# A change to a kernel

A Trainium2 kernel in raw Bass. Each change is traced through the code before it is run; then its result is given, and at the end why.

## The inputs

The reference program's inputs, by name, type and shape:

~~~text
x: float32 [32, 32, 256]
ctx_1024: float32 [32, 257, 256]
mask_1x1xSxS2_ik1: int32 [1, 1, 32, 257]
L0_xattn_wq: float32 [256, 256]
L0_xattn_bq: float32 [256]
L0_xattn_wk: float32 [256, 256]
L0_xattn_bk: float32 [256]
L0_xattn_wv: float32 [256, 256]
L0_xattn_bv: float32 [256]
L0_xattn_wo: float32 [256, 256]
L0_xattn_bo: float32 [256]
L0_attn_Wq: float32 [256, 256]
L0_attn_Wk: float32 [256, 256]
L0_attn_Wv: float32 [256, 256]
L0_attn_norm_w: float32 [8, 32]
L0_attn_Wo: float32 [256, 256]
L0_attn_bo: float32 [256]
L0_attn_diff_weight: float32 []
L0_ffn_router_w: float32 [8, 256]
L0_ffn_gate_w: float32 [8, 256, 512]
L0_ffn_gate_b: float32 [8, 512]
L0_ffn_up_w: float32 [8, 256, 512]
L0_ffn_up_b: float32 [8, 512]
L0_ffn_down_w: float32 [8, 512, 256]
L0_ffn_down_b: float32 [8, 256]
~~~

## The kernel

This version passes the check below. Parts that the changes do not touch are left out, as marked.

~~~python
from contextlib import ExitStack
import concourse.bass as bass
from concourse import mybir
ALU = mybir.AluOpType
ACT = mybir.ActivationFunctionType
AX = mybir.AxisListType
F32 = mybir.dt.float32
I32 = mybir.dt.int32
U32 = mybir.dt.uint32
P = 128
D = 256
DC = D // P
B = 32
S = 32
K = 257
KM = 256
KT = KM // P
H = 16
HD = D // H
GH = P // S
G = H // GH
HH = H // DC
T = B * S // P
BT = P // S
# ... lines 25 to 27 left out
TOK = B * S
# ... lines 29 to 35 left out
EW = (2 * DC * F + FT * D)
LATE = 2
NCH = TOK // 512
MASKED = 10000.0
BIG = 3.0e38
# ... lines 41 to 47 stand in the diff
    def __call__(self, ins):
        self.n += 1
        ins.then_inc(self.sem, 1)
        self.eng.wait_ge(self.sem, self.base + self.n)
def tile_loop(eng, steps, per_tile, body):
    body(0, True, False, False)
    body(1, True, True, False)
    before = steps.n
    with eng.Fori(2, T) as t:
        steps.base, steps.n = (t - 2) * per_tile + before, 0
        body(t, True, True, True)
        assert steps.n == per_tile, (steps.sem, steps.n)
# ... lines 60 to 62 left out
def perceiver_program(nc, x, ctxT, ctx_tailT, mask, wqT, wkT, wvT, columns, woT, bo,
# ... lines 64 to 66 left out
    with ExitStack() as ctx:
        def sb(name, shape, dt=F32):
            return ctx.enter_context(nc.sbuf_tensor(name, shape, dt))
        def sem(name):
            return ctx.enter_context(nc.semaphore(name))
        bank = [ctx.enter_context(nc.psum_tensor(f"bank{i}", [P, 512], F32)) for i in range(8)]
        ident = sb("ident", [P, P])
        ones_col = sb("ones_col", [P, 1])
        ones_rows = sb("ones_rows", [S, P])
# ... lines 76 to 82 stand in the diff
        wq, wk, wv, wo = (sb(n, [P, DC, D]) for n in ("wq", "wk", "wv", "wo"))
        sq, sk, sv, so = (sb(n, [P, DC, D]) for n in ("sq", "sk", "sv", "so"))
        wr = sb("wr", [P, DC, E])
        cols = sb("cols", [P, 4, DC])
# ... lines 87 to 104 left out
        def cut(shape, limit=LATE * EW):
            size = 1
            for n in shape:
                size *= n
            part = arena[:, taken[0]:taken[0] + size]
            taken[0] += size
            assert taken[0] <= limit, (taken[0], limit)
            if len(shape) == 1:
                return part
            names = "abc"[:len(shape)]
            sizes = {n: k for n, k in zip(names, shape)}
            return part.rearrange(f"p ({' '.join(names)}) -> p {' '.join(names)}", **sizes)
# ... lines 117 to 123 stand in the diff
        work = sb("work", [P, G * K + 2 * G * K + DC * KT * 2 * P])
        at = [0]
# ... lines 126 to 130 left out
        p_exp = [piece(G * K).rearrange("p (g k) -> p g k", g=G) for j in range(2)]
        pT = [piece(KT * 2 * P).rearrange("p (k n) -> p k n", k=KT) for c in range(DC)]
# ... lines 133 to 136 left out
        u_rows = piece(F)
        silu = piece(F).rearrange("p (f k) -> p f k", f=FT)
# ... lines 139 to 159 stand in the diff
        stats = sb("stats", [P, 6])
        mv = sb("mv", [P, 2])
# ... lines 162 to 202 left out
        before = sb("before", [P, P])
# ... lines 204 to 231 left out
        table = sb("table", [P, 3, NB], I32)
        ids_i = sb("ids", [P, NB, 2], I32)
# ... lines 234 to 244 stand in the diff
        last_xn2_stored, last_y0_stored, last_slots_stored = (
            sem(n) for n in ("last_xn2_stored", "last_y0_stored", "last_slots_stored"))
        pool_steps, dve_steps, act_steps = sem("pool_steps"), sem("dve_steps"), sem("act_steps")
        consts_ready, var0_ready, rstd0_ready, xn0_ready = (
# ... lines 249 to 262 stand in the diff
            sem(n) for n in ("qk1_ps", "qk1_evac", "q1_bd_ready", "v1_ps", "v1_evac", "s1_ps"))
        s1_ready, exp1_done, attT_ready, o1_ps, o1_evac, y1_ps, ms_ready, rms_ready = (
            sem(n) for n in ("s1_ready", "exp1_done", "attT_ready", "o1_ps", "o1_evac", "y1_ps", "ms_ready", "rms_ready"))
        var2_ready, rstd2_ready, xn2_ready, x2T_ps, x2T_evac, lg_ps, lg_evac = (
            sem(n) for n in ("var2_ready", "rstd2_ready", "xn2_ready", "x2T_ps", "x2T_evac", "lg_ps", "lg_evac"))
        lg_centred, lg_exp, chosen_ready, gates_ready, rank_ps, gT_ready, slots_ready, seed_ps, y0_ready = (
            sem(n) for n in ("lg_centred", "lg_exp", "chosen_ready", "gates_ready", "rank_ps", "gT_ready",
                             "slots_ready", "seed_ps", "y0_ready"))
        q1_bd_half_ready = sem("q1_bd_half_ready")
        p1_fac_ready, att_ready = sem("p1_fac_ready"), sem("att_ready")
        zeros_ready, count_ps, table_ready = (sem(n) for n in ("zeros_ready", "count_ps", "table_ready"))
        get_ready, add_ready = sem("get_ready"), sem("add_ready")
        xgT_ps, xgT_evac, gate_ps, gate_evac, up_ps, up_evac = (
            sem(n) for n in ("xgT_ps", "xgT_evac", "gate_ps", "gate_evac", "up_ps", "up_evac"))
        gT_ps, uT_ps, silu_done, h_ready, down_ps = (
            sem(n) for n in ("gT_ps", "uT_ps", "silu_done", "h_ready", "down_ps"))
# ... lines 279 to 281 left out
        def halves(w):
            return w.rearrange("(c p) n -> p c n", p=P)
        @block.sync
        def _(sp):
            sp.dma_start(x_all[:, :, :], x.rearrange("(t p) d -> p t d", p=P)).then_inc(x_in, 16)
            sp.dma_start(cols[:, :, :], columns).then_inc(small_in, 16)
            sp.dma_start(bo_b[:, :], bo.partition_broadcast(P)).then_inc(small_in, 16)
            sp.dma_start(sbo_b[:, :], sbo.partition_broadcast(P)).then_inc(small_in, 16)
            sp.dma_start(dw[:, :], diff_weight.partition_broadcast(P)).then_inc(small_in, 16)
# ... lines 291 to 298 stand in the diff
                sp.dma_start(ctx_b[j][:, :, :],
                             ctxT.rearrange("(c p) (t j) k -> p c t j k", p=P, j=BT)[:, :, t, j, 0:KM]
                             ).then_inc(ctx_in[j], 16)
            load_context(0, 0)
            sp.dma_start(wo[:, :, :], halves(woT)).then_inc(wo_in, 16)
            for j in range(1, BT):
                load_context(0, j)
            for dst, src in ((sq, sqT), (sk, skT), (sv, svT), (so, soT), (wr, routerT)):
                sp.dma_start(dst[:, :, :], halves(src)).then_inc(self_in, 16)
# ... lines 308 to 312 left out
            sp.dma_start(expert_x[TOK:TOK + P, :], zeros[:, :]).then_inc(pads_in, 16)
            sp.dma_start(out[TOK:TOK + P, :], zeros[:, :]).then_inc(pads_in, 16)
# ... lines 315 to 328 stand in the diff
                    sp.dma_start(arena[:, bass.ds(at_e + k * DC * F, DC * F)].rearrange("p (c f) -> p c f", c=n),
                                 src.rearrange("e (c p) f -> p e c f", p=P)[:, bass.ds(e, 1), :, :].squeeze(1)
                                 ).then_inc(signal, 16)
            def body(s):
                fixed = isinstance(s, int)
                for j in range(BT):
# ... lines 335 to 344 stand in the diff
                                     ).then_inc(last_xn2_stored if fixed and s - 3 >= TA else xn2_stored, 16)
                if not fixed or s >= 3:
                    sp.wait_ge(y0_ready, s - 2)
                    sp.dma_start(out[bass.ds((s - 3) * P, P), :], y0[:, :]
                                 ).then_inc(last_y0_stored if fixed and s - 3 >= TA else y0_stored, 16)
# ... lines 350 to 359 left out
            def load_ids(first, after):
                with sp.Fori(first, after) as n:
                    row = sp.value_load(table[0:1, 2, bass.ds(n, 1)], min_val=0, max_val=SLOTS - P)
                    sp.dma_start(ids_i[:, bass.ds(n, 1), :].squeeze(1), slots[bass.ds(row, P), :]).then_inc(ids_in, 16)
                    sp.wait_ge(ids_in, 16 * (n + 1))
                    settle(sp)
            sp.wait_ge(o_ps, B)
# ... lines 367 to 378 left out
        def _(pool):
# ... lines 380 to 411 left out
            g.tensor_tensor(rstd0[:, :], rstd0[:, :], neg_half[:, :], ALU.pow).then_inc(rstd0_ready, 1)
            pool.wait_ge(xn0_ready, T)
# ... lines 414 to 429 stand in the diff
                g.indirect_dma_start(
                    out=xg, out_offset=None, in_=expert_x,
                    in_offset=bass.IndirectOffsetOnAxis(ap=get_i[:, 0:1], axis=0)).then_inc(rows_in, 16)
            def add(n):
                pool.wait_ge(add_ready, n + 1)
                settle(pool)
                g.indirect_dma_start(
# ... lines 437 to 447 stand in the diff
                                         p1_fac[:, :].unsqueeze(2).to_broadcast([P, H, S]), ALU.mult))
                    p1_v = s1[:, :, :].rearrange("p (h i) k -> p h i k", i=2)
                    g.tensor_tensor(att[:, :, :], p1_v[:, :, 0, :], p1_v[:, :, 1, :], ALU.add).then_inc(att_ready, 1)
                if last:
                    gather(2)
# ... lines 453 to 459 stand in the diff
                    settle(pool)
                    g.tensor_scalar(rms[:, :], rms[:, :], one_m_dw[:, 0:1], None, ALU.mult).then_inc(rms_ready, 1)
                    pool.wait_ge(var2_ready, t - 1)
                    settle(pool)
# ... lines 464 to 470 stand in the diff
                    step(g.tensor_scalar(rstd[:, :], mv[:, 1:2], LN_EPS, None, ALU.add))
                    g.tensor_tensor(rstd[:, :], rstd[:, :], neg_half[:, 0:1], ALU.pow).then_inc(rstd1_ready, 1)
                if attend:
                    pool.wait_ge(qk1_evac, t)
                    q4 = qk1[:, 0, :, :].rearrange("p c (b q) -> p c b q", b=BT)
                    for c in range(1 if before_last else DC):
                        ins = g.tensor_tensor(
                            q1_bd[:, c, :, :, :],
                            q4[:, c, :, :].unsqueeze(2).to_broadcast([P, BT, HH, S]),
# ... lines 480 to 486 stand in the diff
                        pool.wait_ge(xn2_stored, 16 * TA)
# ... lines 488 to 513 left out
        def _(pe):
            step = Steps(pe, None)
            mm = nc.tensor.matmul
            pe.wait_ge(consts_ready, 1)
            pe.wait_ge(valid_diag_ready, 1)
            mm(bank[7][:, 0:S], ones_rows[:, :], valid_diag[:, :], start=True, stop=True).then_inc(valid_ps, 1)
# ... lines 520 to 525 left out
            pe.wait_ge(wq_in, 16)
            for n in range(NCH):
# ... lines 528 to 530 left out
                for oc in range(DC):
                    for c in range(DC):
# ... lines 533 to 549 stand in the diff
                ins = mm(bank[3][:, 0:D], cols[:, 2, c:c + 1].to_broadcast([P, P]), wo[:, c, :],
                         start=(c == 0), stop=(c == DC - 1))
            ins.then_inc(bias_ps, 1)
            pe.wait_ge(tails_evac, 1)
            def first(t, n=0):
                return isinstance(t, int) and t <= n
            def project(t, j):
# ... lines 557 to 571 left out
                for kt in range(KT):
                    for c in range(DC):
                        ins = mm(bank[1][:, kt * D:(kt + 1) * D], ctx_b[j][:, c, kt * P:(kt + 1) * P], wv[:, c, :],
                                 start=(c == 0), stop=(c == DC - 1))
                ins.then_inc(v_ps, 1)
            def scores(t, j, c):
# ... lines 578 to 584 stand in the diff
                    pe.wait_ge(batch_ready, b + 1)
                for g in (2 * c, 2 * c + 1):
                    if not (isinstance(b, int) and b == 0 and g < 2):
                        pe.wait_ge(s_masked, 4 * b + g - 1)
# ... lines 589 to 595 stand in the diff
                b = t * BT + j
# ... lines 597 to 607 stand in the diff
                    for g in range(2):
                        ins = nc.tensor.transpose(bank[4 + c][:, kt * 2 * P + g * P:kt * 2 * P + (g + 1) * P],
                                                  p_exp[j % 2][:, 2 * c + g, kt * P:(kt + 1) * P], ident[:, :])
                ins.then_inc(pT_ps, 1)
            def weigh(t, j):
# ... lines 613 to 639 stand in the diff
                return {T: bank[6], T + 1: bank[7]}.get(t, bank[1]) if isinstance(t, int) else bank[1]
            def count_choices(to):
                mm(to[:, 0:E], ones_sq[:, :], chosen_sum[:, :], start=True, stop=True).then_inc(count_ps, 1)
            def block_rows(n):
                pe.wait_ge(rows_in, 16 * (n + 1))
                if not first(n):
# ... lines 646 to 713 left out
            def close_rank(t):
# ... lines 715 to 717 left out
                if not first(t, 2):
                    pe.wait_ge(slots_ready, t - 2)
                mm(aside[:, 0:E], before[:, :], chosen[:, :], start=True, stop=False)
                mm(aside[:, 0:E], ones_sq[:, :], chosen_sum[:, :], start=False, stop=True)
                nc.tensor.transpose(aside[0:E, P:2 * P], gates[:, :], ident[:, :]).then_inc(rank_ps, 1)
            def close_seed(t):
# ... lines 724 to 733 stand in the diff
            def attend_qk(t):
                if first(t, 1):
                    pe.wait_ge(self_in, 16 * 8)
                pe.wait_ge(x1T_evac, t)
                for n, w in enumerate((sq, sk)):
                    for oc in range(DC):
# ... lines 740 to 758 left out
            def body(t, cross, attend, close):
                before_last, last = (isinstance(t, int) and t == n for n in (T, T + 1))
                for j in range(BT):
                    pt, pj = (t, j - 1) if j else (t - 1, BT - 1)
                    has_prev = cross if j else (not first(t) and (cross or attend))
# ... lines 764 to 771 left out
                    if before_last and j == 0:
                        pe.wait_ge(slots_ready, TA)
                        pe.wait_ge(k_evac, B)
# ... lines 775 to 797 left out
                    if last and j == 2:
# ... lines 799 to 804 stand in the diff
                        pe.wait_ge(o_evac, B)
# ... lines 806 to 830 left out
        def _(act):
            a = nc.scalar
            for i in range(T // 2):
                act.wait_ge(xT0_ps, 2 * i + 2)
# ... lines 835 to 840 stand in the diff
            def block_gate(n, follow=True):
                act.wait_ge(gate_ps, n + 1)
                a.copy(g_rows, bank[0][:, :]).then_inc(gate_evac, 1)
# ... lines 844 to 858 left out
            def body(t, cross, attend, close):
                misc = bank[7]
                before_last, last = (isinstance(t, int) and t == n for n in (T, T + 1))
                turned, aside = (bk[:, 0:D].rearrange("p (c k) -> p c k", c=DC) for bk in (
                    misc, bank[6] if before_last else misc if last else bank[1]))
                for j in range(BT):
                    b = t * BT + j
# ... lines 866 to 871 stand in the diff
                                               bias=cols[:, 1, oc:oc + 1])
# ... lines 873 to 876 left out
                    if cross:
                        act.wait_ge(v_ps, b + 1)
                        a.copy(v[i][:, :, :], bank[1][:, :].rearrange("p (k d) -> p k d", k=KT)).then_inc(v_evac, 1)
                    if has_prev:
                        act.wait_ge(pT_ps, 2 * b - 1)
                        a.copy(pT[0][:, :, :], bank[4][:, :].rearrange("p (k n) -> p k n", k=KT)).then_inc(pT0_evac, 1)
                    if j == 2 and attend:
                        act.wait_ge(x1T_ps, t)
                        a.copy(xn1T[:, :, :], turned).then_inc(x1T_evac, 1)
                    for g in range(G):
# ... lines 887 to 893 stand in the diff
                            act.wait_ge(x2T_ps, t - 1)
                            a.copy(xn2T[:, :, :], aside).then_inc(x2T_evac, 1)
                        if g == 1 and j == 2 and attend:
                            act.wait_ge(qk1_ps, t)
                            a.activation(qk1[:, :, :, :], misc[:, :].rearrange("p (n c k) -> p n c k", n=2, c=DC),
# ... lines 899 to 904 left out
                        if g == 1 and j == 0 and close:
                            act.wait_ge(o1_ps, t - 1)
                            a.copy(o1T[:, :, :], aside).then_inc(o1_evac, 1)
                            a.activation(o1_sq[:, :, :], aside, ACT.Square).then_inc(o1_evac, 1)
                        if g == 3 and j == 2 and attend:
                            act.wait_ge(v1_ps, t)
                            a.copy(v1[:, :], misc[:, 0:D]).then_inc(v1_evac, 1)
# ... lines 912 to 931 left out
        def _(dve):
# ... lines 933 to 935 left out
            dve.wait_ge(x_in, 16)
# ... lines 937 to 939 left out
            w.tensor_copy(block_no[:, :], block_i[:, :])
# ... lines 941 to 950 stand in the diff
            step(w.tensor_reduce(all_masked[:, :], masked[:, :], AX.X, ALU.min))
            step(w.tensor_scalar(row_valid[:, :], all_masked[:, :], -1.0, 1.0, ALU.mult, ALU.add))
            dve.wait_ge(consts_ready, 1)
            w.tensor_scalar(valid_diag[:, :], ident[0:S, 0:S], row_valid[0:S, 0:1], None, ALU.mult
                            ).then_inc(valid_diag_ready, 1)
            dve.wait_ge(rstd0_ready, 1)
            for t in range(T):
                w.tensor_scalar(xn_all[:, t, :], x_all[:, t, :], mv0[:, t, 0:1], rstd0[:, t:t + 1],
                                ALU.subtract, ALU.mult).then_inc(xn0_ready, 1)
            w.tensor_reduce(parity[:, :], head_mask[:, :].rearrange("p (a b) -> p b a", b=2), AX.X, ALU.add)
            dve.wait_ge(valid_ps, 1)
            w.tensor_scalar(q_factor[:, :], bank[7][:, 0:S], -QSCALE, None, ALU.mult).then_inc(q_factor_ready, 1)
            dve.wait_ge(q_factor_ready, 1)
            dve.wait_ge(small_in, 16 * 4)
            for n in range(NCH):
                for oc in range(DC):
                    dve.wait_ge(q0_ps, 2 * n + oc + 1)
                    w.scalar_tensor_tensor(
                        qT[:, oc, n * 512:(n + 1) * 512].rearrange("p (b q) -> p b q", q=S),
                        bank[4 + 2 * n + oc][:, :].rearrange("p (b q) -> p b q", q=S), cols[:, 0, oc:oc + 1],
                        q_factor[:, :].unsqueeze(1).to_broadcast([P, 512 // S, S]), ALU.add, ALU.mult
                        ).then_inc(q0_evac, 1)
# ... lines 973 to 986 stand in the diff
            w.tensor_scalar(sign[:, 1:2], dw[:, :], -1.0, None, ALU.mult)
            step(w.tensor_scalar(one_m_dw[:, :], dw[:, :], -1.0, 1.0, ALU.mult, ALU.add))
            w.tensor_scalar(sbo_s[:, :], sbo_b[:, :], one_m_dw[:, 0:1], None, ALU.mult)
# ... lines 990 to 993 left out
            def mask_scores(t, j, g):
                b = t * BT + j
                dve.wait_ge(s_ps, 4 * b + g + 1)
                if not (isinstance(b, int) and b == 0):
                    dve.wait_ge(exp_done, 4 * (b - 1) + g + 1)
                settle(dve)
# ... lines 1000 to 1013 stand in the diff
                settle(dve)
                w.bn_aggr(m[:, :], st[:, :]).then_inc(ready, 1)
            def make_table(first, after):
                blocks = after - first
                step(w.tensor_tensor(nblocks_t[:, :, :], nblocks[:, :].unsqueeze(1).to_broadcast([P, E, E]),
# ... lines 1019 to 1054 left out
            def get(n):
# ... lines 1056 to 1058 left out
                w.tensor_copy(get_i[:, :], ids_i[:, bass.ds(n, 1), 0]).then_inc(get_ready, 1)
# ... lines 1060 to 1085 left out
            def body(t, cross, attend, close):
                misc = bank[7]
                before_last, last = (isinstance(t, int) and t == n for n in (T, T + 1))
                aside = bank[6] if before_last else misc if last else bank[1]
                for j in range(BT):
# ... lines 1091 to 1096 stand in the diff
                        step(w.reciprocal(p1_inv[:, :], p1_sum[:, :]))
                        w.tensor_tensor(p1_fac[:, :].rearrange("p (h i) -> p h i", i=2),
                                        p1_inv[:, :].rearrange("p (h i) -> p h i", i=2),
                                        sign[:, :].unsqueeze(1).to_broadcast([P, H // 2, 2]), ALU.mult
# ... lines 1101 to 1103 left out
                    if j == 3 and close:
# ... lines 1105 to 1108 left out
                        step(w.scalar_tensor_tensor(gate_den[:, :], lg_sum[:, :], 1e-9, chosen_e[:, :],
                                                    ALU.mult, ALU.add))
                        step(w.reciprocal(gate_inv[:, :], gate_den[:, :]))
                        w.tensor_scalar(gates[:, :], lg_m[:, :], gate_inv[:, 0:1], None, ALU.mult
                                        ).then_inc(gates_ready, 1)
                    if cross:
# ... lines 1115 to 1122 stand in the diff
                    if j == 0 and close:
                        dve.wait_ge(att_ready, t - 1)
# ... lines 1125 to 1161 left out
                    if j == 1 and attend:
                        dve.wait_ge(y_ps, t)
                        if isinstance(t, int) and t == 1:
                            dve.wait_ge(xb_ready, 1)
# ... lines 1166 to 1179 left out
                    if j == 3 and attend:
                        dve.wait_ge(s1_ps, t)
                        step(w.transpose(s1[:, :, :].rearrange("p h k -> p (h k)"), misc[:, :]))
                        step(w.tensor_reduce(s1_max[:, :], s1[:, :, :], AX.X, ALU.max))
# ... lines 1184 to 1191 stand in the diff
                        dve.wait_ge(lg_ps, t - 1)
                        w.tensor_copy(lg[:, :], aside[:, 0:E]).then_inc(lg_evac, 1)
                    if has_prev:
# ... lines 1195 to 1205 stand in the diff
                                        ).then_inc(xn1_ready, 1)
                    if j == 1 and close:
# ... lines 1208 to 1261 left out
    ins = {
        "x": a["x"].reshape(TOK, D),
        "ctxT": ctx.transpose(2, 0, 1),
        "ctx_tailT": ctx[:, KM, :].T,
        "mask": a["mask_1x1xSxS2_ik1"].reshape(S, K),
        "wqT": a["L0_xattn_wq"].T, "wkT": a["L0_xattn_wk"].T, "wvT": a["L0_xattn_wv"].T,
# ... lines 1268 to 1286 left out
    args.append(nc.dram_tensor("v_tail_d", (G * B, D), F32, kind="Internal").ap())
# ... lines 1288 to 1293 left out
~~~

## The check

Each version is built for the chip and then run in the instruction-level simulator with its race detector on. The run must end, and the outputs must be finite and agree with the reference within bounds. A version can fail by a data race, a semaphore race, a deadlock, NaN or inf, wrong values, a read of memory that it has not written, or a refusal by the build. The simulator fills memory that was never written with NaN and refuses most reads of bytes that still belong to an earlier tile.

## Change 1, to the kernel above

~~~diff
--- before.py
+++ after.py
@@ -41,7 +41,7 @@
 LN_EPS = 1e-5
 RMS_EPS = 1.1920928955078125e-07
 QSCALE = HD ** -0.5
-POOL_STEPS, DVE_STEPS = 4, 33
+POOL_STEPS, DVE_STEPS = 4, 27
 class Steps:
     def __init__(self, eng, sem):
         self.eng, self.sem, self.n, self.base = eng, sem, 0, 0
@@ -76,7 +76,6 @@
         head_mask = sb("head_mask", [P, HH])
         parity = sb("parity", [P, 2])
         expert_from = sb("expert_from", [P, E])
-        group_mask = sb("group_mask", [P, D])
         neg_half = sb("neg_half", [P, T])
         same_query = sb("same_query", [P, S])
         head_dims = sb("head_dims", [P, GH * HD])
@@ -117,7 +116,7 @@
         ctx_b = [cut([DC, KM]) for _ in range(BT)]
         kT = [cut([DC, K]) for _ in range(2)]
         v = [cut([KT, D]) for _ in range(2)]
-        q_bd = [cut([DC, 2, S]) for _ in range(2)]
+        q_bd = [cut([DC, 2, S]) for _ in range(BT)]
         taken[0] = E * EW - 2 * T * D
         xn_all = cut([T, D], E * EW)
         xnT_all = cut([DC, TOK], E * EW)
@@ -139,21 +138,20 @@
         hT = piece(F).rearrange("p (f k) -> p f k", f=FT)
         y_rows = piece(D)
         x_all = sb("x_all", [P, T, D])
-        qT = sb("qT", [P, DC, TOK])
+        qT = sb("qT", [P, DC, TOK + P])
         stats0 = sb("stats0", [P, T, 6])
         mv0 = sb("mv0", [P, T, 2])
         rstd0 = sb("rstd0", [P, T])
-        ctx_tail = sb("ctx_tail", [P, DC, G, B])
+        ctx_tail = sb("ctx_tail", [P, DC, B])
         k_tail = sb("k_tail", [P, DC, B])
-        v_tail_m = sb("v_tail_m", [P, D])
-        v_end = [sb(f"v_end{j}", [G, D]) for j in range(BT)]
+        v_tail = sb("v_tail", [P, DC, B])
         s_min = sb("s_min", [P, G])
         p_sum = [sb(f"p_sum{i}", [P, G]) for i in range(2)]
-        p_inv = sb("p_inv", [P, G])
-        inv_q = [sb(f"inv_q{i}", [P, G, S]) for i in range(2)]
-        p_end = sb("p_end", [G, P])
+        p_inv = [sb(f"p_inv{i}", [P, G]) for i in range(2)]
+        spread = sb("spread", [P, G, 2, BT, S])
         o_even = sb("o_even", [P, DC, S])
-        o_both = sb("o_both", [P, DC, S])
+        o_raw = sb("o_raw", [P, DC, P])
+        o_sum = sb("o_sum", [P, DC, P])
         oT = sb("oT", [P, DC, P])
         x1 = sb("x1", [P, D])
         x1b = sb("x1b", [P, D])
@@ -234,11 +232,10 @@
         ids = ids_i[:, :, :].bitcast(F32)
         get_i = sb("get_i", [P, 1], I32)
         add_i = sb("add_i", [P, 1], I32)
-        x_in, small_in, wq_in, wkv_in, wo_in, self_in, tail_in, vtail_in = (
-            sem(n) for n in ("x_in", "small_in", "wq_in", "wkv_in", "wo_in", "self_in", "tail_in", "vtail_in"))
+        x_in, small_in, wq_in, wkv_in, wo_in, self_in, tail_in = (
+            sem(n) for n in ("x_in", "small_in", "wq_in", "wkv_in", "wo_in", "self_in", "tail_in"))
         mask_in = sem("mask_in")
         ctx_in = [sem(f"ctx_in{j}") for j in range(BT)]
-        vend_in = [sem(f"vend_in{j}") for j in range(BT)]
         experts_in, late_in, empty_in, pads_in, xn2_stored, y0_stored, slots_stored, ids_in, rows_in, rows_added = (
             sem(n) for n in ("experts_in", "late_in", "empty_in", "pads_in", "xn2_stored", "y0_stored",
                              "slots_stored", "ids_in", "rows_in", "rows_added"))
@@ -249,14 +246,15 @@
             sem(n) for n in ("consts_ready", "var0_ready", "rstd0_ready", "xn0_ready"))
         xT0_ps, xT0_evac, q0_ps, q0_evac, valid_diag_ready, valid_ps, q_factor_ready = (
             sem(n) for n in ("xT0_ps", "xT0_evac", "q0_ps", "q0_evac", "valid_diag_ready", "valid_ps", "q_factor_ready"))
-        ktail_ps, tails_evac, vtail_ps, xb_ready = (
-            sem(n) for n in ("ktail_ps", "tails_evac", "vtail_ps", "xb_ready"))
+        tails_ps, tails_evac, xb_ready = (sem(n) for n in ("tails_ps", "tails_evac", "xb_ready"))
         k_ps, k_evac, v_ps, v_evac, batch_ready = (
             sem(n) for n in ("k_ps", "k_evac", "v_ps", "v_evac", "batch_ready"))
         s_ps, s_masked, exp_done, inv_ready = (sem(n) for n in ("s_ps", "s_masked", "exp_done", "inv_ready"))
         bias_ps, bias_ready = sem("bias_ps"), sem("bias_ready")
-        pT_ps, pT0_evac, pT1_evac, end_ps, end_evac, o_ps, o_evac = (
-            sem(n) for n in ("pT_ps", "pT0_evac", "pT1_evac", "end_ps", "end_evac", "o_ps", "o_evac"))
+        head_dims_ready = sem("head_dims_ready")
+        pT_ps, pT0_evac, pT1_evac, o_ps, o_evac = (
+            sem(n) for n in ("pT_ps", "pT0_evac", "pT1_evac", "o_ps", "o_evac"))
+        spread_ready, spread_ps, oT_ready = (sem(n) for n in ("spread_ready", "spread_ps", "oT_ready"))
         y_ps, var1_ready, rstd1_ready, xn1_ready, x1T_ps, x1T_evac = (
             sem(n) for n in ("y_ps", "var1_ready", "rstd1_ready", "xn1_ready", "x1T_ps", "x1T_evac"))
         qk1_ps, qk1_evac, q1_bd_ready, v1_ps, v1_evac, s1_ps = (
@@ -291,8 +289,7 @@
             for h in range(GH):
                 sp.dma_start(mask_i[h * S:(h + 1) * S, :], mask).then_inc(mask_in, 16)
             sp.dma_start(wq[:, :, :], halves(wqT)).then_inc(wq_in, 16)
-            for g in range(G):
-                sp.dma_start(ctx_tail[:, :, g, :], halves(ctx_tailT)).then_inc(tail_in, 16)
+            sp.dma_start(ctx_tail[:, :, :], halves(ctx_tailT)).then_inc(tail_in, 16)
             sp.dma_start(wk[:, :, :], halves(wkT)).then_inc(wkv_in, 16)
             sp.dma_start(wv[:, :, :], halves(wvT)).then_inc(wkv_in, 16)
             def load_context(t, j):
@@ -315,14 +312,6 @@
             for t in range(TA, T):
                 sp.dma_start(expert_x[t * P:(t + 1) * P, :], zeros[:, :]).then_inc(pads_in, 16)
                 sp.dma_start(out[t * P:(t + 1) * P, :], zeros[:, :]).then_inc(pads_in, 16)
-            sp.wait_ge(tails_evac, 2)
-            sp.dma_start(v_tail_d, v_tail_m[:, :]).then_inc(vtail_in, 16)
-            sp.wait_ge(vtail_in, 16)
-            def load_tail(b, j):
-                sp.dma_start(v_end[j][:, :], v_tail_d.rearrange("(g b) d -> g b d", b=B)[:, bass.ds(b, 1), :]
-                             .squeeze(1)).then_inc(vend_in[j], 16)
-            for j in range(BT - 1):
-                load_tail(j, j)
             def load_expert(e, signal):
                 at_e = (E - 1 - e) * EW
                 for k, (src, n) in enumerate(((gate_w, DC), (up_w, DC), (down_w, FT))):
@@ -335,10 +324,6 @@
                     if not fixed or s < T:
                         sp.wait_ge(v_ps, (s - 1) * BT + j + 1)
                         load_context(s, j)
-                    if not fixed or s < T or (s == T and j == 0):
-                        if not (fixed and s == 1 and j == 0):
-                            sp.wait_ge(o_ps, (s - 1) * BT + j)
-                        load_tail(s * BT + j - 1, (j - 1) % BT)
                     if j == 1 and (not fixed or s >= 3):
                         sp.wait_ge(xn2_ready, s - 2)
                         sp.dma_start(expert_x[bass.ds((s - 3) * P, P), :], xn2[:, :]
@@ -414,16 +399,25 @@
             pool.wait_ge(bias_ready, 1)
             g.tensor_tensor(x_all[:, :, :], x_all[:, :, :],
                             bo_b[:, :].unsqueeze(1).to_broadcast([P, T, D]), ALU.add).then_inc(xb_ready, 1)
-            def prepare_batch(t, j):
-                i = j % 2
+            def prepare(b, slot):
+                g.tensor_tensor(
+                    q_bd[slot][:, :, :, :],
+                    qT[:, :, bass.ds(b * S, S)].unsqueeze(2).to_broadcast([P, DC, 2, S]),
+                    parity[:, :].unsqueeze(1).unsqueeze(3).to_broadcast([P, DC, 2, S]), ALU.mult).then_inc(batch_ready, 1)
+            def prepare_ahead(t, j):
                 b = t * BT + j
-                if not isinstance(t, int) or b >= 2:
-                    pool.wait_ge(o_ps, b - 1)
-                g.tensor_tensor(
-                    q_bd[i][:, :, :, :],
-                    qT[:, :, bass.ds(b * S, S)].unsqueeze(2).to_broadcast([P, DC, 2, S]),
-                    parity[:, :].unsqueeze(1).unsqueeze(3).to_broadcast([P, DC, 2, S]), ALU.mult)
-                g.tensor_copy(kT[i][:, :, KM:K], k_tail[:, :, bass.ds(b, 1)]).then_inc(batch_ready, 1)
+                if not (isinstance(b, int) and b == 0):
+                    pool.wait_ge(s_ps, 4 * b)
+                prepare(b + BT - 1, (j - 1) % BT)
+            def spread_batch(t, j):
+                pool.wait_ge(inv_ready, t * BT + j + 1)
+                if j == 0 and not (isinstance(t, int) and t == 0):
+                    pool.wait_ge(spread_ps, t)
+                every_query = same_query[:, :].unsqueeze(1).to_broadcast([P, G, S])
+                g.tensor_tensor(spread[:, :, 0, j, :], every_query,
+                                p_inv[j % 2][:, :].unsqueeze(2).to_broadcast([P, G, S]), ALU.mult)
+                g.tensor_tensor(spread[:, :, 1, j, :], every_query,
+                                p_exp[j % 2][:, :, KM:K].to_broadcast([P, G, S]), ALU.mult).then_inc(spread_ready, 1)
             def gather(n):
                 pool.wait_ge(get_ready, n + 1)
                 settle(pool)
@@ -437,11 +431,15 @@
                     out=out, out_offset=bass.IndirectOffsetOnAxis(ap=add_i[:, 0:1], axis=0),
                     in_=y_rows, in_offset=None, compute_op=ALU.add).then_inc(rows_added, 16)
             pool.wait_ge(q0_evac, 2 * NCH)
-            pool.wait_ge(tails_evac, 2)
+            pool.wait_ge(head_dims_ready, 1)
+            for b in range(BT - 1):
+                prepare(b, b)
             def body(t, cross, attend, close):
                 before_last, last = (isinstance(t, int) and t == n for n in (T, T + 1))
+                if attend:
+                    spread_batch(t - 1, BT - 1)
                 if cross:
-                    prepare_batch(t, 0)
+                    prepare_ahead(t, 0)
                 if close:
                     pool.wait_ge(p1_fac_ready, t - 1)
                     step(g.tensor_tensor(s1[:, :, :], s1[:, :, :],
@@ -453,7 +451,8 @@
                     add(0)
                     gather(3)
                 if cross:
-                    prepare_batch(t, 1)
+                    spread_batch(t, 0)
+                    prepare_ahead(t, 1)
                 if close:
                     pool.wait_ge(ms_ready, t - 1)
                     step(g.tensor_tensor(rms[:, :], ms[:, :], neg_half[:, 0:1], ALU.pow))
@@ -464,7 +463,8 @@
                     step(g.tensor_scalar(rstd2[:, :], mv2[:, 1:2], LN_EPS, None, ALU.add))
                     g.tensor_tensor(rstd2[:, :], rstd2[:, :], neg_half[:, 0:1], ALU.pow).then_inc(rstd2_ready, 1)
                 if cross:
-                    prepare_batch(t, 2)
+                    spread_batch(t, 1)
+                    prepare_ahead(t, 2)
                 if attend:
                     pool.wait_ge(var1_ready, t)
                     settle(pool)
@@ -480,7 +480,8 @@
                             head_mask[:, :].unsqueeze(1).unsqueeze(3).to_broadcast([P, BT, HH, S]), ALU.mult)
                     ins.then_inc(q1_bd_ready, 1)
                 if cross:
-                    prepare_batch(t, 3)
+                    spread_batch(t, 2)
+                    prepare_ahead(t, 3)
                 if close:
                     if before_last:
                         pool.wait_ge(pads_in, 32 * (1 + T - TA))
@@ -533,17 +534,17 @@
                         ins = mm(bank[4 + 2 * n + oc][:, :], wq[:, c, oc * P:(oc + 1) * P],
                                  xnT_all[:, c, n * 512:(n + 1) * 512], start=(c == 0), stop=(c == DC - 1))
                     ins.then_inc(q0_ps, 1)
-            pe.wait_ge(tail_in, 16 * G)
+            pe.wait_ge(tail_in, 16)
             pe.wait_ge(wkv_in, 32)
             for oc in range(DC):
                 for c in range(DC):
-                    ins = mm(bank[1][:, oc * B:(oc + 1) * B], wk[:, c, oc * P:(oc + 1) * P], ctx_tail[:, c, 0, :],
+                    ins = mm(bank[1][:, oc * B:(oc + 1) * B], wk[:, c, oc * P:(oc + 1) * P], ctx_tail[:, c, :],
                              start=(c == 0), stop=(c == DC - 1))
-            ins.then_inc(ktail_ps, 1)
-            for c in range(DC):
-                ins = mm(bank[2][:, 0:D], ctx_tail[:, c, :, :].rearrange("p g b -> p (g b)"), wv[:, c, :],
-                         start=(c == 0), stop=(c == DC - 1))
-            ins.then_inc(vtail_ps, 1)
+            for oc in range(DC):
+                for c in range(DC):
+                    ins = mm(bank[1][:, (DC + oc) * B:(DC + oc + 1) * B], wv[:, c, oc * P:(oc + 1) * P], ctx_tail[:, c, :],
+                             start=(c == 0), stop=(c == DC - 1))
+            ins.then_inc(tails_ps, 1)
             pe.wait_ge(wo_in, 16)
             pe.wait_ge(small_in, 16 * 4)
             for c in range(DC):
@@ -578,7 +579,6 @@
                 b = t * BT + j
                 i = j % 2
                 if first(b):
-                    pe.wait_ge(tails_evac, 2)
                     pe.wait_ge(bias_ready, 1)
                 if c == 0:
                     pe.wait_ge(k_evac, b + 1)
@@ -589,7 +589,7 @@
                     for half in range(2):
                         at_q, at_s = 64 * (g % 2) + 32 * half, 64 * half
                         ins = mm(bank[2 + g % 2][at_s:at_s + 64, 0:K],
-                                 q_bd[i][at_q:at_q + 32, c, :, :].rearrange("p h q -> p (h q)"),
+                                 q_bd[j][at_q:at_q + 32, c, :, :].rearrange("p h q -> p (h q)"),
                                  kT[i][at_q:at_q + 32, c, :], start=True, stop=True)
                     ins.then_inc(s_ps, 1)
             def turn(t, j, c):
@@ -597,11 +597,6 @@
                 pe.wait_ge(exp_done, 4 * b + 2 * c + 2)
                 if first(b):
                     pe.wait_ge(q0_evac, 2 * NCH)
-                if c == 1:
-                    if not first(b):
-                        pe.wait_ge(o_evac, b)
-                    nc.tensor.transpose(bank[6][0:G, P:2 * P], p_exp[j % 2][:, :, KM:K].squeeze(2),
-                                        ident[:, :]).then_inc(end_ps, 1)
                 if not first(b):
                     pe.wait_ge(pT0_evac if c == 0 else pT1_evac, b)
                 for kt in range(KT):
@@ -613,27 +608,17 @@
                 b = t * BT + j
                 pe.wait_ge(v_evac, b + 1)
                 pe.wait_ge(pT0_evac, b + 1)
-                pe.wait_ge(end_evac, b + 1)
-                pe.wait_ge(vend_in[j], 16 * (t + 1))
-                pe.wait_ge(inv_ready, b + 1)
-                for g in range(G):
-                    at_o = 64 * (g % 2)
-                    mm(bank[6][at_o:at_o + 64, 2 * P + (g // 2) * S:2 * P + (g // 2 + 1) * S], head_dims[:, :],
-                       inv_q[j % 2][:, g, :], start=True, stop=True)
+                if not first(b):
+                    pe.wait_ge(o_evac, b)
                 for c in range(DC):
                     if c == 1:
                         pe.wait_ge(pT1_evac, b + 1)
                         settle(pe)
-                    for kt in range(KT + 1):
+                    for kt in range(KT):
                         for r in range(4):
-                            o = bank[6][32 * r:32 * r + 32, c * 64:(c + 1) * 64]
                             d0 = c * P + 32 * r
-                            if kt < KT:
-                                ins = mm(o, v[j % 2][:, kt, d0:d0 + 32], pT[c][:, kt, 64 * r:64 * r + 64],
-                                         start=(kt == 0), stop=False)
-                            else:
-                                ins = mm(o, v_end[j][:, d0:d0 + 32], p_end[:, (64 * r) % P:(64 * r) % P + 64],
-                                         start=False, stop=True)
+                            ins = mm(bank[6][32 * r:32 * r + 32, c * 64:(c + 1) * 64], v[j % 2][:, kt, d0:d0 + 32],
+                                     pT[c][:, kt, 64 * r:64 * r + 64], start=(kt == 0), stop=(kt == KT - 1))
                 ins.then_inc(o_ps, 1)
             misc = bank[7]
             def place(t):
@@ -724,10 +709,17 @@
                 aside = place(t)
                 pe.wait_ge(gT_ready, t - 1)
                 mm(aside[:, 0:D], gatesT[:, :], bd_r[:, :], start=True, stop=True).then_inc(seed_ps, 1)
-            def attend_project(t):
-                pe.wait_ge(o_evac, BT * t)
+            def attend_spread(t):
+                pe.wait_ge(spread_ready, BT * t)
                 if not first(t, 1):
                     pe.wait_ge(s1_ready, t - 1)
+                for g in range(G):
+                    c, half = divmod(g, 2)
+                    ins = mm(misc[64 * half:64 * half + 64, c * 2 * P:(c + 1) * 2 * P], head_dims[:, :],
+                             spread[:, g, :, :, :].rearrange("p n b q -> p (n b q)"), start=True, stop=True)
+                ins.then_inc(spread_ps, 1)
+            def attend_project(t):
+                pe.wait_ge(oT_ready, t)
                 for c in range(DC):
                     ins = mm(misc[:, 0:D], oT[:, c, :], wo[:, c, :], start=(c == 0), stop=(c == DC - 1))
                 ins.then_inc(y_ps, 1)
@@ -799,6 +791,8 @@
                         block_turn(3)
                     if j == 2 and attend:
                         attend_v(t)
+                    if j == 0 and attend:
+                        attend_spread(t)
                     if has_prev:
                         weigh(pt, pj)
                     if before_last and j == 0:
@@ -835,6 +829,7 @@
                 a.copy(xnT_all[:, :, 2 * i * P:(2 * i + 2) * P].rearrange("p c (t k) -> p t c k", t=2),
                        bank[i][:, :].rearrange("p (t c k) -> p t c k", t=2, c=DC)).then_inc(xT0_evac, 1)
             act.wait_ge(small_in, 16 * 4)
+            act.wait_ge(tails_evac, 1)
             def block_rows(n):
                 act.wait_ge(xgT_ps, n + 1)
                 a.copy(xgT, bank[5][:, 0:D].rearrange("p (c k) -> p c k", c=DC)).then_inc(xgT_evac, 1)
@@ -866,6 +861,7 @@
                     i = j % 2
                     has_prev = cross if j else (not (isinstance(t, int) and t <= 0) and (cross or attend))
                     if cross:
+                        a.copy(kT[i][:, :, KM:K], k_tail[:, :, bass.ds(b, 1)])
                         act.wait_ge(k_ps, b + 1)
                         for oc in range(DC):
                             ins = a.activation(kT[i][:, oc, 0:KM], bank[0][:, oc * KM:(oc + 1) * KM], ACT.Identity,
@@ -887,7 +883,7 @@
                         if cross:
                             act.wait_ge(s_masked, 4 * b + g + 1)
                             if g == 0 and not (isinstance(b, int) and b < 2):
-                                act.wait_ge(inv_ready, b - 1)
+                                act.wait_ge(spread_ready, b - 1)
                             a.activation(p_exp[i][:, g, :], s_m[g][:, :], ACT.Exp, bias=s_min[:, g:g + 1], scale=-1.0,
                                          accum_out=p_sum[i][:, g:g + 1]).then_inc(exp_done, 1)
                         if g == 1 and j == 2 and close:
@@ -941,10 +937,6 @@
             for t in range(T):
                 ins = w.bn_aggr(mv0[:, t, :], stats0[:, t, :])
             ins.then_inc(var0_ready, 1)
-            step(w.memset(group_mask[:, :], 0.0))
-            for i in range(G):
-                ins = w.memset(group_mask[i * B:(i + 1) * B, i * (D // G):(i + 1) * (D // G)], 1.0)
-            step(ins)
             dve.wait_ge(mask_in, 16 * GH)
             step(w.tensor_scalar(masked[:, :], mask_i[:, :], 0.0, 1.0, ALU.is_equal, ALU.mult))
             w.tensor_scalar(mask_add[:, :], masked[:, :], MASKED, None, ALU.mult)
@@ -973,14 +965,15 @@
             step(w.memset(head_dims[:, :], 0.0))
             for h in range(GH):
                 w.memset(head_dims[h * S:(h + 1) * S, h * HD:(h + 1) * HD], 1.0)
-            w.tensor_reduce(same_query[:, :], ident[:, :].rearrange("p (h q) -> p q h", q=S), AX.X, ALU.add)
-            dve.wait_ge(ktail_ps, 1)
+            w.memset(qT[:, :, TOK:TOK + P], 0.0)
+            w.tensor_reduce(same_query[:, :], ident[:, :].rearrange("p (h q) -> p q h", q=S), AX.X, ALU.add
+                            ).then_inc(head_dims_ready, 1)
+            dve.wait_ge(tails_ps, 1)
             for oc in range(DC):
-                ins = w.tensor_scalar(k_tail[:, oc, :], bank[1][:, oc * B:(oc + 1) * B], cols[:, 1, oc:oc + 1], None,
+                w.tensor_scalar(k_tail[:, oc, :], bank[1][:, oc * B:(oc + 1) * B], cols[:, 1, oc:oc + 1], None,
                                       ALU.add)
-            ins.then_inc(tails_evac, 1)
-            dve.wait_ge(vtail_ps, 1)
-            w.tensor_tensor(v_tail_m[:, :], bank[2][:, 0:D], group_mask[:, :], ALU.mult).then_inc(tails_evac, 1)
+            w.tensor_copy(v_tail[:, :, :], bank[1][:, DC * B:2 * DC * B].rearrange("p (c b) -> p c b", c=DC)
+                          ).then_inc(tails_evac, 1)
             dve.wait_ge(bias_ps, 1)
             w.tensor_tensor(bo_b[:, :], bo_b[:, :], bank[3][:, 0:D], ALU.add).then_inc(bias_ready, 1)
             w.memset(sign[:, 0:1], 1.0)
@@ -1000,14 +993,19 @@
                 w.tensor_tensor_reduce(out=s_m[g][:, :], in0=bank[2 + g % 2][:, 0:K], in1=mask_add[:, :], scale=1.0,
                                        scalar=BIG, op0=ALU.add, op1=ALU.min, accum_out=s_min[:, g:g + 1]
                                        ).then_inc(s_masked, 1)
-            def spread_inverse(t, j):
-                b = t * BT + j
-                dve.wait_ge(exp_done, 4 * b + 4)
-                if not (isinstance(b, int) and b < 2):
-                    dve.wait_ge(o_ps, b - 1)
-                step(w.reciprocal(p_inv[:, :], p_sum[j % 2][:, :]))
-                w.tensor_tensor(inv_q[j % 2][:, :, :], same_query[:, :].unsqueeze(1).to_broadcast([P, G, S]),
-                                p_inv[:, :].unsqueeze(2).to_broadcast([P, G, S]), ALU.mult).then_inc(inv_ready, 1)
+            def invert_sums(b, i):
+                dve.wait_ge(exp_done, 4 * b)
+                if not (isinstance(b, int) and b <= 2):
+                    dve.wait_ge(spread_ready, b - 2)
+                w.reciprocal(p_inv[i][:, :], p_sum[i][:, :]).then_inc(inv_ready, 1)
+            def finish_weighing(t):
+                dve.wait_ge(spread_ps, t)
+                both = bank[7][:, :].rearrange("p (c n k) -> p c n k", c=DC, n=2)
+                tail = v_tail[:, :, bass.ds((t - 1) * BT, BT)].unsqueeze(3).to_broadcast([P, DC, BT, S])
+                step(w.tensor_tensor(o_sum[:, :, :].rearrange("p c (b q) -> p c b q", b=BT),
+                                     both[:, :, 1, :].rearrange("p c (b q) -> p c b q", b=BT), tail, ALU.mult))
+                step(w.tensor_tensor(o_sum[:, :, :], o_sum[:, :, :], o_raw[:, :, :], ALU.add))
+                w.tensor_tensor(oT[:, :, :], o_sum[:, :, :], both[:, :, 0, :], ALU.mult).then_inc(oT_ready, 1)
             def norm_stats(x_ap, st, m, ready):
                 settle(dve)
                 step(w.bn_stats(st[:, :], x_ap))
@@ -1091,6 +1089,8 @@
                     b = t * BT + j
                     pj = (j - 1) % BT
                     has_prev = cross if j else (not (isinstance(t, int) and t <= 0) and (cross or attend))
+                    if has_prev:
+                        invert_sums(b, pj % 2)
                     if j == 0 and close:
                         dve.wait_ge(exp1_done, t - 1)
                         step(w.tensor_reduce(p1_sum[:, :], s1[:, :, :], AX.X, ALU.add))
@@ -1115,8 +1115,6 @@
                         mask_scores(t, j, 0)
                         mask_scores(t, j, 1)
                     if has_prev:
-                        dve.wait_ge(end_ps, b)
-                        w.tensor_copy(p_end[:, :], bank[6][0:G, P:2 * P]).then_inc(end_evac, 1)
                         dve.wait_ge(pT_ps, 2 * b)
                         w.tensor_copy(pT[1][:, :, :], bank[5][:, :].rearrange("p (k n) -> p k n", k=KT)
                                       ).then_inc(pT1_evac, 1)
@@ -1184,8 +1182,6 @@
                         w.tensor_tensor(s1[:, :, :], s1[:, :, :],
                                         s1_max[:, :].unsqueeze(2).to_broadcast([P, H, S]), ALU.subtract
                                         ).then_inc(s1_ready, 1)
-                    if cross:
-                        spread_inverse(t, j)
                     if last and j == 2:
                         block_up(3)
                     if j == 2 and close:
@@ -1195,11 +1191,11 @@
                         dve.wait_ge(o_ps, b)
                         o4 = bank[6][:, 0:P].rearrange("p (c a q) -> p c a q", c=DC, a=2)
                         step(w.tensor_scalar(o_even[:, :, :], o4[:, :, 0, :], parity[:, 0:1], None, ALU.mult))
-                        step(w.scalar_tensor_tensor(o_both[:, :, :], o4[:, :, 1, :], parity[:, 1:2],
-                                                    o_even[:, :, :], ALU.mult, ALU.add))
-                        w.tensor_tensor(oT[:, :, pj * S:(pj + 1) * S], o_both[:, :, :],
-                                        bank[6][:, 2 * P:2 * P + DC * S].rearrange("p (c q) -> p c q", c=DC),
-                                        ALU.mult).then_inc(o_evac, 1)
+                        w.scalar_tensor_tensor(o_raw[:, :, pj * S:(pj + 1) * S], o4[:, :, 1, :], parity[:, 1:2],
+                                               o_even[:, :, :], ALU.mult, ALU.add).then_inc(o_evac, 1)
+                    if j == 0 and attend:
+                        dve.wait_ge(o_evac, t * BT)
+                        finish_weighing(t)
                     if j == 1 and attend:
                         dve.wait_ge(rstd1_ready, t)
                         w.tensor_scalar(xn1[:, :], x1[:, :], mv[:, 0:1], rstd[:, 0:1], ALU.subtract, ALU.mult
~~~

### Trace

**Step 1. Hunks in order.**
- `DVE_STEPS` 33 to 27; `POOL_STEPS` stays 4.
- `group_mask` goes. `q_bd` grows from 2 to 4 slots; `qT` gains P columns.
- `ctx_tail` loses its G axis. `v_tail_m`, `v_end`, `inv_q`, `p_end` and `o_both` go. `v_tail`, `spread`, `o_raw` and `o_sum` come; `p_inv` gets two slots.
- Semaphores: the `vtail_in`, `vend_in`, `end_*` and split tail ones go; `tails_ps`, `head_dims_ready`, `spread_ready`, `spread_ps` and `oT_ready` come.
- SP: one tail load; the `v_tail_d` round trip and `load_tail` go.
- Pool: `prepare` three batches ahead; `spread_batch` one batch behind.
- PE: both tails in bank 1; no transpose of the last key; `weigh` runs KT steps; `attend_spread` writes bank 7.
- ACT: copies the `kT` tail column; exp waits on `spread_ready`.
- DVE: `invert_sums`, `finish_weighing`, new `o_raw` evacuation.

**Step 2. Step count and space.** Does the assert on `steps.n` still hold? `spread_inverse` gave 1 step x 4. The evacuation gave 2 x 4 and now gives 1 x 4. `finish_weighing` adds 2. 33 - 4 - 4 + 2 = 27. The Pool additions use no `step`. Named SBUF buffers change by -256+256-192-256-1024+64+4-256+1024-128+256-64+256 = -316 words, so they shrink. The arena gains 2 x 128 words under the `LATE * EW` assert. F is 512 if one `g_rows` copy fills a bank, and then the limit is 6144. The printed pieces total 2048+1028+1024+512 = 4612.

**Step 3. Tails.** K tails take bank 1 columns 0:64, V tails 64:128. Each group of two matmuls closes before the next `start=True`, so cleared bits harm nothing. The outputs are 128 rows by 32 columns, matching `v_tail[P, DC, B]`. DVE reads after `tails_ps`, and its last copy increments `tails_evac`. PE waits for `tails_evac` 1 before projecting, which protects bank 1. ACT waits for it before reading `k_tail`. Bank 2 now has no tail to protect, so the removed wait for 2 loses nothing.

**Step 4. `kT` tail on ACT.** `a.copy(kT[i][:, :, KM:K], ...)` runs before the `k_ps` wait. Could scores of b-2 still read that slot? ACT ran the last exp of b-2 only after `s_masked` 4(b-2)+4, and DVE incremented that after `s_ps` of the same value. The old reads are over. PE's `k_evac` wait for b+1 is met by a later ACT instruction of the same strict FIFO queue, so the column is covered.

**Step 5. `q_bd` ring.** Batches 0, 1, 2 go to slots 0, 1, 2. At b=0 batch 3 goes to slot 3, unused so far. At b=1 the wait is `s_ps` 4, then batch 4 goes to slot 0, whose reader was batch 0. A middle trip, b=9: `s_ps` 36, batch 12, slot 0, reader batch 8 complete. At b=31: `s_ps` 124, batch 34, slot 2, columns 1088:1120 of 1152. Those columns are written by `w.memset(qT[:, :, TOK:TOK + P], 0.0)` before `head_dims_ready`, which Pool awaits. `batch_ready` counts in batch order and PE reads `q_bd[j]`, j = b mod 4.

**Step 6. Surplus writes against late experts.** Batches 32 to 34 are written with no reader, in arena space that late weights appear to reuse. SP has `sp.wait_ge(o_ps, B)`. Exp and inversion chains alone reach only `spread_ready` 30, which leaves batches 33 and 34 open. However, PE at t=8, j=0 issues `attend_spread(t)` before `weigh(pt, pj)`, and it waits for `spread_ready` 32. Pool makes that increment in `spread_batch(7, 3)`, after `prepare(34)`. Thus `o_ps` 32 follows the surplus writes. The same chain covers Pool's last read of `p_exp` in `work`.

**Step 7. Inverse and spread rings.** `invert_sums(b, pj % 2)` handles batch b-1 after `exp_done` 4b. At b=3 it waits for `spread_ready` 1, so batch 0 has left `p_inv[0]`; at b=32 it waits for 30, so batch 29 has left `p_inv[1]`. Exp of batch 2 waits for `spread_ready` 1 before overwriting `p_exp[0]` and `p_sum[0]`. PE's turn of b-2 precedes ACT's wait for `pT_ps` 2b-1. Pool's `spread` at j=0 of t waits for `spread_ps` t, the read of tile t-1.

**Step 8. Can these waits form a cycle?** Pool's order in tile t is spread 4t-1, prepare 4t+3, close, spread 4t, prepare 4t+4, close, spread 4t+1, prepare 4t+5, attend, spread 4t+2, prepare 4t+6, close. Exp 4t+2 needs spread 4t, after `p1_fac_ready` from DVE j=0. Exp 4t+3 needs spread 4t+1, behind `var2_ready`. The exact DVE line is left out, but `x2T_ps` is consumed by ACT at j=2, and it needs that norm earlier. Spread 4t+2 lies behind `qk1_evac` from ACT j=2, and exp 4t+4 needs it. PE's `attend_spread(t)` needs `inv_ready` 4t, made at the top of DVE j=0 from exps already fed with scores. Nothing there needs `weigh` of 4t-1. DVE's wait for `spread_ready` b-2 is older still. The graph goes forward.

**Step 9. `attend_spread`.** Bank 7: rows 64*half, columns c*256 plus 256, with free size 2 x 4 x 32 = 256. Four single matmuls fill 512 columns on both halves. No partial sum is open, so bit clearing is harmless. `head_dims` maps head h to rows 16h, so g covers features 64g. Plane 0 gives the inverse sum, plane 1 the raw last exp. `s1_ready` t-1 frees bank 7; at t=1, `q0_evac` was awaited earlier. `head_dims` reaches PE through Pool's `head_dims_ready` wait.

**Step 10. `finish_weighing`.** v_tail x exp, plus `o_raw`, times inverse: the old result algebraically. Each DVE operation has at most one PSUM input. It waits for `o_evac` 4t and `spread_ps` t, and its dependent operations are stepped. `attend_project` waits for `oT_ready` before overwriting bank 7, so reader and writer do not collide. `oT` is rewritten only after DVE saw `y_ps` of the previous tile.

**Step 11. Bank 6 and `o_even`.** `weigh(b)` waits for `o_evac` b before writing. The next `o_even` write follows `o_ps`, hence the previous `o_evac`, closing the removed step. Groups for c=0 end at kt=1 before c=1 starts, and the four r are separate quadrants; `stop` moved to KT-1. At t=8 `oT_ready` follows `o_evac` 32 on DVE, so the old protection at `attend_project` survives. The order of the left-out closing calls cannot be read.

**Step 12. Operand rules.** Pool touches only SBUF: `spread`, `same_query`, `p_inv`, `p_exp`. The broadcasts come from a size-1 axis. Unused `v_tail_d` has no remaining printed user.

**Step 13. Weighing.** No fault was found. The riskiest new access is Pool's surplus write of `q_bd` near the late weight loads; `attend_spread(t)` standing ahead of `weigh(pt, pj)` closes it. Left-out lines leave some doubt. The forecast is that the version passes.

Verdict before the run: it passes the check (chance of passing: 86 in 100).

### Result

The version deadlocked.

~~~text
DeadlockException: Deadlock detected!
simulate(): machine quiescent with 14 timeline(s) still parked — deadlock:
  Core 0: DVE waits for PL, PL waits for DVE.
  The program has branches, so an instruction said to be still to come may never run.
  Core 0: DVE is stuck at I-3287 (TensorScalarPtr, kernel.py:1201): rstd1_ready (Sem164) is 0 and must be >= 1. PL I-421 (TensorTensor, kernel.py:472) would add 1, but comes 5 instructions after I-413, where PL is stuck; 2 more instructions would add to it.
  Core 0: PL is stuck at I-413 (TensorTensor, kernel.py:417): inv_ready (Sem150) is 5 and must be >= 6. DVE I-3290 (Reciprocal, kernel.py:1000) would add 1, but comes 2 instructions after I-3287, where DVE is stuck; 6 more instructions wo
~~~

## Trying a fix

DVE's wait, `rstd1_ready` 0 of 1, is tile 1, j=1, before `xn1`. Pool's wait, `inv_ready` 5 of 6, is `spread_batch(1, 1)`, since 1*4+1+1 = 6. The sixth increment is `invert_sums(6, 1)` at the top of DVE's j=2, after the stuck `xn1`. Pool issues the first `rstd1_ready` only after that spread, which the change put ahead of it. The message is cut after "6 more instructions wo". `spread_batch(t, 1)` must follow `rstd1_ready` yet precede exp 4t+3; just after the `rstd` power does both. `spread_batch(t, 0)` likewise asks for DVE's j=1 ahead of `rms_ready` and `rstd2_ready`. DVE's waits for these are left out, so a j=0 wait could likely close the same cycle; that spread moves behind both.

~~~diff
--- before.py
+++ after.py
@@ -452,5 +452,4 @@
                     gather(3)
                 if cross:
-                    spread_batch(t, 0)
                     prepare_ahead(t, 1)
                 if close:
@@ -464,5 +463,5 @@
                     g.tensor_tensor(rstd2[:, :], rstd2[:, :], neg_half[:, 0:1], ALU.pow).then_inc(rstd2_ready, 1)
                 if cross:
-                    spread_batch(t, 1)
+                    spread_batch(t, 0)
                     prepare_ahead(t, 2)
                 if attend:
@@ -471,4 +470,6 @@
                     step(g.tensor_scalar(rstd[:, :], mv[:, 1:2], LN_EPS, None, ALU.add))
                     g.tensor_tensor(rstd[:, :], rstd[:, :], neg_half[:, 0:1], ALU.pow).then_inc(rstd1_ready, 1)
+                if cross:
+                    spread_batch(t, 1)
                 if attend:
                     pool.wait_ge(qk1_evac, t)
~~~

DVE can now pass `xn1` and reach the sixth inversion. Spreads keep their batch order, so `spread_ready` and `POOL_STEPS` keep their counts. Exp 4t+2 now waits behind `var2_ready`, which likely comes by DVE's j=1 and needs only older exps. The `spread_ready` wait of exp 4t+3 needs nothing of this tile's `q1_bd`. No space changes. The remaining risk is a race or ordering fault in tiles 2 to 9, which the first run never reached. Chance of passing: 82 in 100.

The patched version passed the check.

The run confirms that `spread_batch(t, 1)` behind `rstd1_ready` cures the deadlock, and it met no race or ordering fault in later tiles; the patched version was not run on a chip. Moving `spread_batch(t, 0)` behind `rms_ready` and `rstd2_ready` rested on a guess at left-out DVE waits and was not tested alone. It adds order that the message does not call for, and the printed lines do not show whether it is needed.

## Why change 1 failed

The rule comes from the code and the message: a wait must not precede, on its engine, the increment that its producer needs first. Before the change two things kept it. DVE's `spread_inverse(t, j)` made the inverse of batch 4t+1 within j=1, ahead of `xn1`, and Pool's `prepare_batch(t, 2)` waited only for `o_ps` 4t+1, the weighing of batch 4t. On a chip the same semaphore waits would hang (not run).

The trace in hindsight. Step 8 went wrong. It listed Pool's order as "spread 4t+1, prepare 4t+5, attend, spread 4t+2" and then checked which exp needs each spread, `var2_ready`, `qk1_evac` and PE's `attend_spread(t)`. It never asked where DVE waits for what the attend block makes. The printed last diff lines, `if j == 1 and attend:` with `dve.wait_ge(rstd1_ready, t)`, come after `invert_sums(b, pj % 2)` for j=1 and before the one for j=2, so the fault could be worked out beforehand. "The graph goes forward" is therefore false.

Step 8 also ties `exp` 4t+3 to spread 4t+1, which is right, but that spread itself could not occur in tile 1. Step 6 is right about the order in Pool's and PE's streams, but the failing version never gets as far as `spread_ready` 32; the patched version does. Step 13, "No fault was found", rests on step 8 and falls with it.

To carry over. When a change adds a wait to one engine's stream, list every increment which that engine issues after it, find where the producer waits for those, and compare that place with where the producer makes the awaited increment.
